# One-hot ring depth, DVE slot order of one-hots, scan and pick, narrower per-edge scalars, and the repacked SBUF area

A Trainium2 kernel in raw Bass, reviewed for correctness before it was run.

## The reference

~~~python
import numpy as np
import jax
import jax.numpy as jnp
def _softmax(x, axis=-1):
    return jax.nn.softmax(x, axis=axis)
def _gelu(x):
    return jax.nn.gelu(x, approximate=True)
def _silu(x):
    return jax.nn.silu(x)
def _sigmoid(x):
    return jax.nn.sigmoid(x)
def _layernorm(x, axis=-1, eps=1e-05):
    m = jnp.mean(x, axis=axis, keepdims=True)
    v = jnp.var(x, axis=axis, keepdims=True)
    return (x - m) / jnp.sqrt(v + eps)
def _scatter_add(tgt, idx, src, axis=0):
    return tgt.at[idx].add(src)
def _segment_sum(src, seg, n):
    return jax.ops.segment_sum(src, seg, n)
kernel_name = 'mk_gnn_resnorm_d2_gnn_r32_619fd0'
def setup_inputs(seed: int=0):
    np.random.seed(seed)
    _w = jnp.asarray
    def _rec_inputs():
        import jax
        import jax.numpy as jnp
        _gk = jax.random.key(seed)
        x = -0.000202 + 1 * jax.random.normal(jax.random.fold_in(_gk, 1), (3125, 128), jnp.float32)
        src = jax.random.randint(jax.random.fold_in(_gk, 2), (100000,), 0, 3125, jnp.int32)
        dst = jax.random.randint(jax.random.fold_in(_gk, 3), (100000,), 0, 3125, jnp.int32)
        _o = jnp.argsort(dst, stable=True)
        src = src[_o]
        dst = dst[_o]
        edge_weight = jax.random.uniform(jax.random.fold_in(_gk, 13), (100000,), jnp.float32, 0.0, 1)
        return (x, src, dst, edge_weight)
    x, src, dst, edge_weight = _rec_inputs()
    def _L0_gnn_setup():
        import jax, jax.numpy as jnp
        import numpy as np
        N_NODES = 50000
        N_EDGES = 25000
        HID = 128
        key = jax.random.key(seed)
        ks = jax.random.split(key, 10)
        s_msg = 1.0 / np.sqrt(2 * HID + 1)
        s_u1 = 1.0 / np.sqrt(2 * HID)
        s_u2 = 1.0 / np.sqrt(HID)
        return {'z': jax.random.normal(ks[0], (N_NODES, HID), dtype=jnp.float32), 'edge_weight': jax.random.uniform(ks[1], (N_EDGES,), dtype=jnp.float32), 'edge_src': jax.random.randint(ks[2], (N_EDGES,), 0, N_NODES), 'edge_dst': jax.random.randint(ks[3], (N_EDGES,), 0, N_NODES), 'Wm': jax.random.normal(ks[4], (2 * HID + 1, HID), dtype=jnp.float32) * s_msg, 'bm': jax.random.normal(ks[5], (HID,), dtype=jnp.float32) * s_msg, 'W1': jax.random.normal(ks[6], (2 * HID, HID), dtype=jnp.float32) * s_u1, 'b1': jax.random.normal(ks[7], (HID,), dtype=jnp.float32) * s_u1, 'W2': jax.random.normal(ks[8], (HID, HID), dtype=jnp.float32) * s_u2, 'b2': jax.random.normal(ks[9], (HID,), dtype=jnp.float32) * s_u2}
    _L0_gnn_all = _L0_gnn_setup()
    _L0_gnn_in = {k: v for k, v in _L0_gnn_all.items() if k in ('Wm', 'bm', 'W1', 'b1', 'W2', 'b2')}
    del _L0_gnn_all
    def _L1_gnn_setup():
        import jax, jax.numpy as jnp
        import numpy as np
        N_NODES = 50000
        N_EDGES = 25000
        IN_CH, HID_CH, OUT_CH = (128, 256, 128)
        def _glorot(key, shape):
            fan_in, fan_out = (shape[1], shape[0])
            lim = float(np.sqrt(6.0 / (fan_in + fan_out)))
            return jax.random.uniform(key, shape, jnp.float32, -lim, lim)
        def _sage_conv(x, src, dst, Wl, bl, Wr, n_nodes):
            msg = x[src]
            agg = jax.ops.segment_sum(msg, dst, num_segments=n_nodes)
            deg = jax.ops.segment_sum(jnp.ones((src.shape[0],), x.dtype), dst, num_segments=n_nodes)
            mean = agg / jnp.maximum(deg, 1.0)[:, None]
            return mean @ Wl.T + bl + x @ Wr.T
        key = jax.random.key(seed)
        ks = jax.random.split(key, 8)
        x = jax.random.normal(ks[0], (N_NODES, IN_CH), jnp.float32)
        edge_index = jax.random.randint(ks[1], (2, N_EDGES), 0, N_NODES, jnp.int64)
        return {'x': x, 'edge_index': edge_index, 'W1l': _glorot(ks[2], (HID_CH, IN_CH)), 'b1l': jnp.zeros((HID_CH,), jnp.float32), 'W1r': _glorot(ks[3], (HID_CH, IN_CH)), 'W2l': _glorot(ks[4], (OUT_CH, HID_CH)), 'b2l': jnp.zeros((OUT_CH,), jnp.float32), 'W2r': _glorot(ks[5], (OUT_CH, HID_CH))}
    _L1_gnn_all = _L1_gnn_setup()
    _L1_gnn_in = {k: v for k, v in _L1_gnn_all.items() if k in ('W1l', 'b1l', 'W1r', 'W2l', 'b2l', 'W2r')}
    del _L1_gnn_all
    return {'x': x, 'src': src, 'dst': dst, 'edge_weight': edge_weight, 'L0_gnn_Wm': _L0_gnn_in['Wm'], 'L0_gnn_bm': _L0_gnn_in['bm'], 'L0_gnn_W1': _L0_gnn_in['W1'], 'L0_gnn_b1': _L0_gnn_in['b1'], 'L0_gnn_W2': _L0_gnn_in['W2'], 'L0_gnn_b2': _L0_gnn_in['b2'], 'L1_gnn_W1l': _L1_gnn_in['W1l'], 'L1_gnn_b1l': _L1_gnn_in['b1l'], 'L1_gnn_W1r': _L1_gnn_in['W1r'], 'L1_gnn_W2l': _L1_gnn_in['W2l'], 'L1_gnn_b2l': _L1_gnn_in['b2l'], 'L1_gnn_W2r': _L1_gnn_in['W2r']}
def reference(x, src, dst, edge_weight, L0_gnn_Wm, L0_gnn_bm, L0_gnn_W1, L0_gnn_b1, L0_gnn_W2, L0_gnn_b2, L1_gnn_W1l, L1_gnn_b1l, L1_gnn_W1r, L1_gnn_W2l, L1_gnn_b2l, L1_gnn_W2r):
    import jax
    import jax.numpy as jnp
    def _L0_gnn_ref(z, edge_weight, edge_src, edge_dst, Wm, bm, W1, b1, W2, b2):
        import jax, jax.numpy as jnp
        import numpy as np
        N_NODES = 50000
        N_EDGES = 25000
        HID = 128
        n, H = z.shape
        Wd, Ws, ww = (Wm[:H], Wm[H:2 * H], Wm[2 * H])
        msgs = z[edge_dst] @ Wd + z[edge_src] @ Ws + edge_weight[:, None] * ww[None, :] + bm
        agg = jax.ops.segment_max(msgs, edge_dst, num_segments=n)
        deg = jax.ops.segment_sum(jnp.ones_like(edge_weight), edge_dst, num_segments=n)
        agg = jnp.where(deg[:, None] > 0, agg, jnp.zeros((), dtype=z.dtype))
        W1a, W1b = (W1[:H], W1[H:])
        hidden = jax.nn.relu(z @ W1a + agg @ W1b + b1)
        return hidden @ W2 + b2
    def _L1_gnn_ref(x, edge_index, W1l, b1l, W1r, W2l, b2l, W2r):
        import jax, jax.numpy as jnp
        import numpy as np
        N_NODES = 50000
        N_EDGES = 25000
        IN_CH, HID_CH, OUT_CH = (128, 256, 128)
        def _glorot(key, shape):
            fan_in, fan_out = (shape[1], shape[0])
            lim = float(np.sqrt(6.0 / (fan_in + fan_out)))
            return jax.random.uniform(key, shape, jnp.float32, -lim, lim)
        def _sage_conv(x, src, dst, Wl, bl, Wr, n_nodes):
            msg = x[src]
            agg = jax.ops.segment_sum(msg, dst, num_segments=n_nodes)
            deg = jax.ops.segment_sum(jnp.ones((src.shape[0],), x.dtype), dst, num_segments=n_nodes)
            mean = agg / jnp.maximum(deg, 1.0)[:, None]
            return mean @ Wl.T + bl + x @ Wr.T
        src, dst = (edge_index[0], edge_index[1])
        n = x.shape[0]
        h = _sage_conv(x, src, dst, W1l, b1l, W1r, n)
        h = jax.nn.relu(h)
        out = _sage_conv(h, src, dst, W2l, b2l, W2r, n)
        return out
    edge_index = jnp.stack([src, dst])
    x = _layernorm(x + _L0_gnn_ref(x, edge_weight, src, dst, L0_gnn_Wm, L0_gnn_bm, L0_gnn_W1, L0_gnn_b1, L0_gnn_W2, L0_gnn_b2), axis=-1)
    x = _layernorm(x + _L1_gnn_ref(x, edge_index, L1_gnn_W1l, L1_gnn_b1l, L1_gnn_W1r, L1_gnn_W2l, L1_gnn_b2l, L1_gnn_W2r), axis=-1)
    return x
_drawn_inputs = setup_inputs
def setup_inputs(seed=0):
    import zlib
    import numpy as np
    out = dict(_drawn_inputs(seed))
    spreads = {'L1_gnn_b1l': (0.0, 0.1), 'L1_gnn_b2l': (0.0, 0.1)}
    factors = {'edge_weight': 8.0}
    for name, (base, spread) in spreads.items():
        noise = np.random.default_rng([zlib.crc32(name.encode()), seed]).standard_normal(out[name].shape)
        drawn = base * np.exp(spread * noise) if base else spread * noise
        out[name] = jnp.asarray(drawn.astype(out[name].dtype))
    for name, factor in factors.items():
        out[name] = (out[name] * factor).astype(out[name].dtype)
    return out
~~~

## The kernel before

This version passed the check below.

Parts that the change does not touch are left out, as marked.

~~~python
import concourse.bass as bass
from concourse import mybir
from contextlib import ExitStack
P = 128
N = 3125
F = 128
HID2 = 256
E = 100000
NT = -(-N // P)
LASTN = N - (NT - 1) * P
SB = 256
NS = -(-E // SB)
LASTE = E - (NS - 1) * SB
NG = -(-NS // 2)
BB = -(-NS // P)
BLAST = NS - (BB - 1) * P
EW = 2 * NG * SB
W = 13
COLS = NT * W
AW = N + W
AWORDS = NT * AW // 2
HR = 4
GR = 4
RAW = 5
MR = 2
WR = 2
RC = 16
XG = 4
NX = -(-NT // XG)
NODST = 4095
BIG = 1.7e38
EPS = 1e-5
SLACK = 32
NBL = -(-N // 512)
LATE = NT - 3
ROWS = 4
LOAD = 8
STEP = -(-P // ROWS)
OWN = tuple(range(STEP + 6, NG - 2, STEP))
MERGED = 22 * P
ORDER = (0, 1, 2, 3, 4, 5, 6)
PAIRS = [(t, min(2, NT - t)) for j in ORDER for t in range(4 * j, min(4 * j + 4, NT), 2)]
PAIR_STARTS = [t for t, m in PAIRS]
SOURCES = [h for t, m in PAIRS for h in range(t, t + m)]
CHUNKS = ((0, 4), (4, 8), (8, 12), (12, 16), (16, 19), (19, 22), (22, NT))
MOST = 18
CR = 8
WIDE = 8
PICKS = ((33, 19), (47, 33), (61, 47), (75, 61), (89, 75), (103, 89), (117, 103), (131, 117), (145, 131))
PICKED = tuple(g for g, _ in PICKS)
SPLITS = ((11, 0, 8), (13, 8, 16), (15, 16, 24), (16, 24, NT))
HOTS = 4
RAWS = 3
ROW = AW // 2
SPARE = 1185
FREE = 2 * SPARE
NODES = "a source node, which is below N"
STARTS = "a superbatch's first destination node, which is below N"
def size(t):
    return LASTN if t == NT - 1 else P
def last_group(t):
    return min(NG - 1, 8 * t + 9)
def turn(t):
    return NG if t == NT - 1 else last_group(t)
def span(j):
    return (512 * j, 512 * j + 512) if j < 5 else (2560, MERGED) if j == 5 else (MERGED, N)
# ... lines 67 to 72 left out
def plan():
    made = []
    for p in range(4):
        s = 32 * p + 38
        for q in range(p):
            made.append((s, p, 4 * q, 4 * q + 4, True))
            s += 2
        s = max(s, 32 * p + 49)
        for j in range(p + 1):
            made.append((s, j, 4 * p, 4 * p + 4, j == 0))
            s += 2
    for j in range(4):
        made.append((162 + j, j, 16, 18, j == 0))
    for q in range(4):
        made.append((166 + 2 * q, 4, 4 * q, 4 * q + 4, True))
    for j in range(4):
        made.append((177 + j, j, 18, 20, j == 0))
    made.append((181, 4, 16, 20, True))
    for n, q in enumerate((4, 0, 1, 2, 3)):
        made.append((183 + n, 5, 4 * q, 4 * q + 4, n > 0))
    for j in range(6):
        made.append((190 + j, j, 20, LATE, j == 0))
    return made
PIECES = plan()
LOADS = [c for c, p in enumerate(PIECES) if p[4]]
DEGREES = [(32 * p + 61 + i, p, 9 * i, min(9 * i + 9, NT)) for p in range(4) for i in range(3)]
DEGREES += [(174, 4, 0, 8), (175, 4, 8, 16), (176, 4, 16, NT), (188, 5, 0, NT), (NG + 3, 6, 0, NT)]
DEGREE_SLOTS = [k for k, _, _, h1 in DEGREES if h1 == NT]
DRAIN = ((NG + 2, 0, 4), (NG + 5, 4, 8), (NG + 6, 8, 12), (NG + 8, 12, 18), (NG + 9, 18, LATE))
def landings(g):
    return sum(0 if i in PICKED else 4 - (i in OWN) for i in range(g % GR, g + 1, GR))
def hots(k):
    return [(i, h) for i, (g, a) in enumerate(PICKS) if a <= k < g
            for h in range(NT * (k - a) // (g - a), NT * (k - a + 1) // (g - a))]
def supers(g):
    return range(2 * g, min(2 * g + 2, NS))
def edges(g):
    return len(supers(g)) * SB
def gnn_kernel(nc, x, src, dst, w, Wm, bm, W1, b1, W2, b2, W1lT, b1l, W1rT, W2lT, b2l, W2rT, out):
    f32, i32, bf16, f16, f32r = mybir.dt.float32, mybir.dt.int32, mybir.dt.bfloat16, mybir.dt.float16, mybir.dt.float32r
    ALU, ACT = mybir.AluOpType, mybir.ActivationFunctionType
    def dram(name, shape, dt=f32):
        return nc.dram_tensor(name, shape, dt, kind="Internal").ap()
# ... lines 116 to 127 left out
    with ctx:
        def sb(name, shape, dt=f32):
            return ctx.enter_context(nc.sbuf_tensor(name, shape, dt))
        def sem(name):
            return ctx.enter_context(nc.semaphore(name))
        def carve(base, *shapes):
            at, views = 0, []
            for dt, *dims in shapes:
                words = 1
                for d in dims:
                    words *= d
                words = -(-words // 2) if dt in (bf16, f16) else words
                v = base[:, at:at + words]
                v = v if dt == f32 else v.bitcast(dt)
# ... lines 142 to 156 left out
        ones_b = sb("ones_b", [P, P], bf16)
        first_n = sb("first_n", [P, 8], i32)
        eps = sb("eps", [P, 1])
        large = sb("large", [P, 1], i32)
        cols = sb("cols", [P, 5])
        b2_c = sb("b2_c", [P, F])
# ... lines 163 to 174 left out
        (xin, xT, zs_s, dst_i, src_i, w_s, dst_f, src_f, hi_i, hi_f, lo_f, rel, key_f, ends_f, key3_f, key2_f, res,
         wp_s, mask_s, io_i, num_i, num_f, dn_i, dn_f, bad, over, wd, wdT, ww_row, ww_res, ww_p, none_s, count_e, all_i) = carve(
            adj_w,
            (f32, NT, F), (f32, NT * P), (f32, NT, F),
            (i32, BB, SB), (i32, BB, SB), (f32, BB, SB), (f32, BB, SB), (f32, BB, SB), (i32, BB, SB), (f32, BB, SB),
            (f32, BB, SB), (f32, BB, SB), (f32, BB, SB), (f32, BB, SB), (f32, BB, SB), (f32, BB, P), (f32, BB, SB),
            (bf16, 3, BB, SB), (bf16, BB, SB),
            (i32, 512), (i32, BB), (f32, BB), (i32, BB), (f32, BB), (f32, 6, BB), (f32, 5), (f32, F), (f32, F),
            (f32, F), (f32, F), (bf16, 3, F), (bf16, 2), (f32, BB), (i32, NT))
        high_at, low_at = ROW - 2 * F, ROW - F
        zs_raw = adj_w.rearrange("p (h n) -> p h n", n=ROW)[:, :, low_at:ROW]
        zs_r = [nc.alloc_sbuf_tensor_at(f"zs_r{n}", [P, (h1 - h0) * ROW], f32r, offset=adj_at + 4 * h0 * ROW)[:, :]
                .rearrange("p (h n) -> p h n", n=ROW) for n, (_, h0, h1) in enumerate(SPLITS)]
        zs_high = [z[:, :, high_at:low_at] for z in zs_r]
        zs_low = [z[:, :, low_at:ROW] for z in zs_r]
        def spare(row, rows):
            return adj_w.rearrange("p (h n) -> p h n", n=ROW)[:, row:row + rows, SPARE:SPARE + P]
        keys = [spare(4 * i, 4) for i in range(2)]
        hot_r = [nc.alloc_sbuf_tensor_at(f"hot_r{i}", [P, 4 * ROW], f32r, offset=adj_at + 32 * ((ROW * (8 + 4 * i) + SPARE) // 8))[:, :]
                 .rearrange("p (h n) -> p h n", n=ROW)[:, :, 0:P] for i in range(HOTS)]
        AREA = 15776
        area_at = -(-nc.sbuf_base // 32) * 32
        area = sb("area", [P, AREA])
        (aggT, xr0, xTt, _, tmp, hT, pt, zr, xr1, edge,
         src_n, lo_n, key_n, key3_n, key2_n, gring, hot_l, hot_d, hot_x, S, St, mask, sel, i_key, i_hi, i_rel, quad, raw_w) = carve(
            area,
            (f32, AW), (f32, F), (f32, P), (bf16, P), (f32, P), (f32, P), (bf16, 3, F), (f32, 2, P), (f32, P), (bf16, WR, 512),
            (i32, 2, NS), (f32, 2, NS), (f32, 2, NS), (bf16, 2, 2 * NG), (bf16, NS + 1),
            (f32, GR * 4, F),
            (bf16, HR, 2, P), (bf16, HR, 2, COLS), (bf16, HR, NT + 1),
            (f32, 2, 512), (f32, 512), (bf16, MR, 512), (f32, 2, 2, 2, W),
            (f16, COLS + 1), (bf16, NT + 1), (bf16, W + 1), (bf16, 4, 3 * F), (f32, 1024))
        raw_l = raw_w.rearrange("p (a b) -> p a b", b=512)
        far = [aggT[:, FREE + 256 * i:FREE + 256 * i + 256].bitcast(bf16).rearrange("p (a e) -> p a e", e=P) for i in range(RAWS)]
        quads = quad, raw_w[:, 0:6 * F].bitcast(bf16).rearrange("p (a b) -> p a b", b=3 * F)
        own = raw_w[:, 6 * F:8 * F].rearrange("p (a f) -> p a f", f=F)
        ws = quad.rearrange("p a b -> p (a b)").bitcast(f32)[:, 0:F]
        def raw(g):
            return aggT[:, 512 * g:512 * g + 512] if g < 3 else raw_l[:, g - 3, :]
        wp9 = edge[0:9]
        d0_r = edge[64:65].bitcast(i32).rearrange("p a b -> p (a b)")
        own_r = edge[96:97].bitcast(i32)
        def strips(j):
            a, b = span(j)
            n = 3 if j == 6 else 4
            return n, (b - a) // n
        def degree_rows(j):
            if j < 4:
                at = 24 * ROW + (SPARE if j < 3 else ROW - P)
                return adj_w[:, at:at + P]
            at = 6 * F if j == 5 else 7 * F
            return raw_w[:, at:at + F]
        (_, x1_0, b2b, _, w1l, w2_0, gparts, late, zrT, hB, w2_1, sc_0, sc_1, x1_1) = carve(
            area,
            (f32, AW), (f32, 2, 2, F), (f32, F), (f32, 512), (f32, HID2), (f32, HID2),
            (bf16, NT, 3 * F), (bf16, NT - 20, 3 * F), (f32, 2, 512), (f32, 2, 2, 512), (f32, HID2), (f32, 512),
            (f32, 512), (f32, 2, 2, F))
        G_AT = AW + 5 * F + 512 + 2 * HID2
        RING_AT = G_AT + NT * 3 * F // 2
# ... lines 234 to 256 left out
        def hid(t):
            return hT_last if t == NT - 1 else hT
        (_, ev0, yv0, st2, mv2, sd2, rs2) = carve(
            area, (f32, (NT - MOST) * 2 * F + 8), (f32, 512), (f32, 4, F), (f32, 2, 4, 6), (f32, 2, 4, 2), (f32, 2, 4), (f32, 2, 4))
        (_, yv1, ev1) = carve(area, (f32, G_AT - 2 * HID2 - 512), (f32, 4, F), (f32, 512))
        ev, yv = (ev0, ev1), (yv0, yv1)
        def rx(j):
            return (x1_0, x1_1)[j % 2].rearrange("p a b f -> p (a b) f")
        (q_idx, q_mask, q_wp, q_on, q_rows, q_S, q_carry, q_out, node_i, node, q_dst_i, q_dst, q_junk, q_acc, q_cnt, q_has, q_scl,
         q_end, q_e, q_x, q_xT, q_a, q_aT, q_h, q_y, q_o, q_r, q_wd, q_w1l, q_w2l, q_w2r, q_bm, q_b2l, q_one) = carve(
            adj_w,
            (i32, 2), (bf16, SB), (bf16, SB), (f32, SB), (f32, 2, F), (f32, SB), (f32, 1), (f32, 2, P), (i32, NT), (f32, NT),
            (i32, SB), (f32, SB), (f32, 2 * NT, SB), (f32, 2, NT), (f32, 2, NT), (f32, NT), (f32, NT),
            (i32, NT), (f32, F), (f32, F), (f32, P), (f32, F), (f32, P), (f32, 2, P), (f32, F), (f32, F), (f32, F),
            (f32, F), (f32, HID2), (f32, 2, F), (f32, 2, F), (f32, F), (f32, F), (f32, P))
        bank = [ctx.enter_context(nc.psum_tensor(f"bank{i}", [P, 512], f32)) for i in range(8)]
# ... lines 273 to 300 left out
        t_ps, scanned, sT_ps, st_sb = sem("t_ps"), sem("scanned"), sem("sT_ps"), sem("st_sb")
        made, picked, ae_ps, ae_sb = sem("made"), sem("picked"), sem("ae_ps"), sem("ae_sb")
        l_xr, xr_ps, xr_sb = [sem(f"l_xr{i}") for i in range(2)], sem("xr_ps"), sem("xr_sb")
        deg_ps, deg_sb, scale_sb, scale_st = (sem(n) for n in ("deg_ps", "deg_sb", "scale_sb", "scale_st"))
# ... lines 305 to 324 left out
        IN, LANDED = 96, 32
        PE_RUN, ACT_RUN, DVE_RUN = 2 * NS, NS, 3 * NS + 1
        PE_TILE, ACT_TILE, DVE_TILE = (5, 3, 0), (4, 2, 1), (7, 2, 5)
        DVE_COUNT = 3 * NS + 5
# ... lines 329 to 341 left out
        def tiled(table, t, m):
            return table[t * P:(t + m) * P, :].rearrange("(t p) f -> p t f", p=P)
        def slots(k, off):
            return k - off if 0 <= k - off < NG else None
        def tiles(k, off, late=0):
# ... lines 347 to 349 left out
        SLOTS = NG + 5 + 17
# ... lines 351 to 362 left out
        LAST = len(CHUNKS)
        @block.sync
        def _(sp):
# ... lines 366 to 409 left out
            def load_edges(g):
                n, i = edges(g), g % MR
                if g >= MR:
                    sp.wait_ge(scanned, g - MR + 1)
                sp.dma_start(mask[:, i, 0:n], mask_d[0:1, 512 * g:512 * g + n].broadcast_to([P, n])).then_inc(l_mask[i], 16)
                if g >= WR:
                    sp.wait_ge(t_ps, g - WR + 1)
# ... lines 417 to 424 left out
            def usual():
# ... lines 426 to 467 left out
                def load_key(i):
# ... lines 469 to 471 left out
                    row = src[512 * g:512 * g + 512].rearrange("(o a e) -> o a e", o=1, e=P)
                    sp.dma_start(keys[i % 2].bitcast(i32), row.broadcast_to([P, 4, P])).then_inc(l_key, 16)
                def load_sources():
                    sp.wait_ge(wc_sb, 1)
# ... lines 476 to 479 left out
                for k in range(NG + 5):
# ... lines 481 to 496 left out
                    for n, c in enumerate(LOADS):
                        if PIECES[c][0] - 1 == k:
                            load_quad(n, len([t for t in range(NT) if turn(t) + 12 <= k]))
                sp.wait_ge(made, NS)
                sp.wait_ge(picked, NG)
                sp.wait_ge(t_ps, NG)
                sp.wait_ge(x1_st, 32 * 20)
                for i, (a, b) in enumerate(((0, 8), (8, 16), (16, 20))):
                    sp.dma_start(gparts[:, a:b, :], tiled(parts_d, a, b - a)).then_inc(l_parts[i], 16)
                sp.wait_ge(ae_ps, NS)
                sp.wait_ge(ae_sb, NS)
                sp.wait_ge(x1_st, 32 * (NT - 2))
# ... lines 509 to 666 left out
        def _(act):
# ... lines 668 to 716 left out
            act.wait_ge(nat_T, 7)
            nc.scalar.copy(key2_n[:, 0:NS], bank[0][:, 0:NS]).then_inc(nat_sb, 1)
            copy_raw(2)
            act.wait_ge(wd_T, 1)
# ... lines 721 to 729 left out
            def usual():
                starts = []
                def adjacent(g):
                    for s in supers(g):
# ... lines 734 to 737 left out
                        at = starts[s % RC]
                        act.wait_ge(ae_ps, s + 1)
                        if s:
                            act.wait_ge(ae_sb, s)
                        nc.scalar.copy(adj[:, :, bass.ds(at, W)], A_BANK[s % 2][:, 0:COLS].rearrange("p (h w) -> p h w", w=W))
                        nc.scalar.copy(aggT[:, bass.ds(at, W)], A_BANK[s % 2][:, 384:384 + W]).then_inc(ae_sb, 1)
                def messages(g):
                    n = edges(g)
                    act.wait_ge(sT_ps, g + 1)
                    nc.scalar.copy(St[:, 0:n], S_BANK[:, 0:n]).then_inc(st_sb, 1)
                def copy_xr(t):
                    act.wait_ge(xr_ps, t + 1)
# ... lines 750 to 777 left out
                def key_to_float(i):
                    act.wait_ge(l_key, 16 * (i + 1))
                    nc.scalar.copy(keys[i % 2], keys[i % 2].bitcast(i32)).then_inc(key_float, 1)
                def distance(i, h):
                    u = NT * i + h
# ... lines 783 to 897 left out
        def _(pool):
# ... lines 899 to 905 left out
            def gathers(g):
# ... lines 907 to 914 left out
                for s in supers(g):
                    for u in range(1 if g in OWN and s % 2 else 2):
                        pool.indirect_dma_start(gring[:, g % GR * 4 + s % 2 * 2 + u, :], None, x if g < RAW else zs_d[0:N, :],
                                                bass.IndirectOffsetOnAxis(ap=first_n[:, 2 * s + u:2 * s + u + 1] if g < 2 else src_n[:, u, s:s + 1], axis=0)).then_inc(landed[g % GR], 16)
            for g in range(RAW):
                gathers(g)
# ... lines 921 to 938 left out
            def general():
# ... lines 940 to 953 left out
                def ends(q, free):
                    for t in range(NT):
                        if t:
                            pool.wait_ge(q_dve, free(t))
                        pool.indirect_dma_start(q_e[:, :], None, run_d[0:NS * SB, :],
                                                bass.IndirectOffsetOnAxis(ap=q_end[:, t:t + 1], axis=0)).then_inc(q_ends[q], 16)
                runs(0, zs_d[0:N, :])
# ... lines 961 to 970 left out
        def _(dve):
# ... lines 972 to 985 left out
            nc.vector.memset(none_s[:, :], -BIG)
            link(nc.vector.memset(key3_n[:, :, NS:NS + 1], 0.0))
            dve.wait_ge(consts, 1)
            nc.vector.tensor_copy(i_key[:, 0:COLS], io_i[:, 0:COLS])
            nc.vector.tensor_copy(i_hi[:, 0:NT], io_i[:, 1:NT + 1])
            nc.vector.tensor_copy(i_rel[:, 0:W], io_i[:, 1:W + 1])
            nc.vector.tensor_copy(node_c[:, :], all_i[:, :])
            link(nc.vector.tensor_copy(num_f[:, :], num_i[:, :]))
            link(nc.vector.tensor_scalar(num_f[:, :], num_f[:, :], 8.0, -float(SLACK), ALU.mult, ALU.add))
            dve.wait_ge(l_src, 48)
            link(nc.vector.tensor_scalar(hi_i[:, :, :], src_i[:, :, :], 7, None, ALU.logical_shift_right))
            nc.vector.tensor_copy(hi_f[:, :, :], hi_i[:, :, :])
            dve.wait_ge(dst_f_ready, 1)
            link(nc.vector.tensor_tensor(ends_f[:, :, 0:SB - 1], dst_f[:, :, 0:SB - 1], dst_f[:, :, 1:SB], ALU.not_equal))
            dve.wait_ge(src_T, 1)
            for u in range(2):
                last = nc.vector.tensor_copy(src_n[:, u, :], bank[u][:, 0:NS])
            last.then_inc(src_ready, 1)
            dve.wait_ge(l_next, 48)
# ... lines 1005 to 1037 left out
            nc.vector.scalar_tensor_tensor(key3_f[:, :, :], rel[:, :, :], 1.0, ends_f[:, :, :], ALU.add, ALU.mult).then_inc(rows_ready[2], 1)
            rows_out(6)
            link(nc.vector.tensor_tensor(key2_f[:, :, :], dst_f[:, :, P:SB], after.broadcast_to([P, BB, P]), ALU.is_equal))
            nc.vector.scalar_tensor_tensor(key2_f[:, :, :], hi_f[:, :, P:SB], 1.0, key2_f[:, :, :], ALU.add, ALU.mult).then_inc(rows_ready[3], 1)
            middle = dst_f[:, :, P - 1:P]
            nc.vector.tensor_tensor(bad[:, 0, :].unsqueeze(2), after, first, ALU.subtract)
            nc.vector.tensor_tensor(bad[:, 1, :].unsqueeze(2), middle, first, ALU.is_le)
            nc.vector.tensor_tensor(bad[:, 2, :].unsqueeze(2), middle, after, ALU.is_ge)
            nc.vector.tensor_tensor(bad[:, 3, :].unsqueeze(2), first, num_f[:, :].unsqueeze(2), ALU.is_lt)
            nc.vector.scalar_tensor_tensor(bad[:, 5, :].unsqueeze(2), first, 2.0 * SLACK, num_f[:, :].unsqueeze(2), ALU.subtract, ALU.is_gt)
            link(nc.vector.tensor_scalar(over[0:1, 2:3], dst_f[0:1, 0, 0:1], 0.0, None, ALU.is_gt))
            nc.vector.tensor_tensor(bad[:, 4, :], bad[:, 0, :], count_e[:, :], ALU.is_gt)
            link(nc.vector.tensor_scalar(bad[:, 0, :], bad[:, 0, :], float(W - 1), None, ALU.is_gt))
            nc.vector.tensor_reduce(over[:, 0:1], bad[:, :, 0:BB - 1], mybir.AxisListType.XY, ALU.add)
            link(nc.vector.tensor_reduce(over[0:BLAST, 1:2], bad[0:BLAST, :, BB - 1:BB], mybir.AxisListType.XY, ALU.add))
            link(nc.vector.tensor_reduce(over[:, 3:4], over[:, 0:3], mybir.AxisListType.X, ALU.add))
            nc.vector.tensor_scalar(over[:, 3:4], over[:, 3:4], 1.0, None, ALU.min).then_inc(bad_ready, 1)
            dve.wait_ge(bad_ps, 1)
            nc.vector.tensor_copy(large[0:1, 0:1], bank[4][0:1, 0:1]).then_inc(large_ready, 1)
            dve.wait_ge(wc_ps, 1)
            nc.vector.tensor_tensor(c0_c, bank[5][:, 256:257], b1_c, ALU.add)
            nc.vector.tensor_tensor(wc[:, :], bank[5][:, P:2 * P], w1a[:, :], ALU.add).then_inc(wc_sb, 1)
            dve.wait_ge(nat_sb, 7)
            def usual():
                def one_hots(g):
                    for s in supers(g):
                        if s >= HR:
                            dve.wait_ge(ae_ps, s - HR + 2)
                        r = s % HR
                        for u in range(2):
                            nc.vector.tensor_scalar(hot_l[:, r, u, :], i_key[:, 0:P], lo_n[:, u, s:s + 1], None, ALU.is_equal)
                            nc.vector.tensor_scalar(hot_d[:, r, u, :], i_key[:, 0:COLS], key_n[:, u, s:s + 1], None, ALU.is_equal)
                        nc.vector.tensor_scalar(hot_x[:, r, 0:NT], i_hi[:, 0:NT], key2_n[:, s:s + 1], None, ALU.is_equal).then_inc(made, 1)
                def pick(g):
                    if g >= 2:
                        dve.wait_ge(ae_ps, 2 * (g - 1))
                    lasts = key3_n[:, :, 2 * g:2 * g + 2].unsqueeze(3).broadcast_to([P, 2, 2, W])
                    near = i_rel[:, 0:W].unsqueeze(1).unsqueeze(1).broadcast_to([P, 2, 2, W])
                    nc.vector.tensor_tensor(sel[:, g % 2, :, :, :], near, lasts, ALU.is_equal).then_inc(picked, 1)
                def scan(g):
                    n = edges(g)
                    dve.wait_ge(t_ps, g + 1)
                    dve.wait_ge(l_mask[g % MR], 16 * (g // MR + 1))
                    if g:
                        dve.wait_ge(scanned, g)
                    nc.vector.tensor_tensor_scan(S[:, g % 2, 0:n], mask[:, g % MR, 0:n], (G_BANK if g in PICKED else T_BANK[g % 2])[:, 0:n],
                                                 S[:, (g + 1) % 2, 511:512] if g else 0.0, ALU.min, ALU.max).then_inc(scanned, 1)
                def add_piece(c, j, first):
                    a, b = span(j)
                    acc, made_by = aggT[:, a:b], (bank[0] if j == 6 else L_BANK)
                    dve.wait_ge(piece_ps, c + 1)
                    if c:
                        dve.wait_ge(acc_sb, c)
                    if first:
                        nc.vector.tensor_copy(acc, made_by[:, 0:b - a]).then_inc(acc_sb, 1)
                    else:
                        nc.vector.tensor_tensor(acc, made_by[:, 0:b - a], acc, ALU.add).then_inc(acc_sb, 1)
                def degree_row(j):
                    n, w = strips(j)
                    dve.wait_ge(deg_ps, j + 1)
                    if j in (1, 2, 6):
                        dve.wait_ge(scale_st, 16 * j)
                    nc.vector.tensor_scalar(degree_rows(j)[0:32 * n, 0:w], L_BANK[0:32 * n, 0:w], 1.0, None, ALU.max).then_inc(deg_sb, 1)
                def scale_from(j):
                    n, w = strips(j)
# ... lines 1103 to 1112 left out
                    dve.wait_ge(y_sb, t + 1)
                    link(nc.vector.tensor_tensor(y, y, b2_c[0:k, :], ALU.add))
                    link(nc.vector.bn_stats(st[0:k, 0, :], y))
                    nc.vector.bn_aggr(mv[0:k, 0, :], st[0:k, 0, :]).then_inc(var_sb, 1)
                def normed(t):
                    k = size(t)
                    dve.wait_ge(sd_sb, t + 1)
                    link(nc.vector.reciprocal(rs[0:k, 0:1], sd[0:k, 0:1]))
                    nc.vector.tensor_scalar(hid(t)[0:k, :], tmp[0:k, :], mv[0:k, 0, 0:1], rs[0:k, 0:1], ALU.subtract, ALU.mult).then_inc(x1_sb, 1)
                def three_parts(t):
                    k = size(t)
                    p, rest = (pt[0:k] if t < NT - 2 else part(t)[0:k, :].rearrange("p (a f) -> p a f", f=F)), tmp[0:k, :]
                    if t >= NT - 2:
                        dve.wait_ge(ae_ps, NS)
                    dve.wait_ge(x1_sb, t + 1)
                    link(nc.vector.tensor_copy(p[:, 0, :], hid(t)[0:k, :]))
                    link(nc.vector.tensor_tensor(rest, hid(t)[0:k, :], p[:, 0, :], ALU.subtract))
                    link(nc.vector.tensor_copy(p[:, 1, :], rest))
                    nc.vector.tensor_tensor(p[:, 2, :], rest, p[:, 1, :], ALU.subtract).then_inc(parts_sb, 1)
                def low_part(n, h0, h1):
                    dve.wait_ge(zs_high_sb, n + 1)
                    k = size(h0)
                    nc.vector.tensor_tensor(zs_low[n][0:k], zs_raw[0:k, h0:h1, :], zs_high[n][0:k].bitcast(f32), ALU.subtract).then_inc(zs_low_sb, 1)
                for k in range(SLOTS):
                    if k < NG:
                        scan(k)
                    for c, s, j, h0, h1, _ in pieces(k, 1) + pieces(k):
                        if (s if j == 5 else s + (h1 - h0) // 2 - 1) == k:
                            add_piece(c, j, j not in [p[1] for p in PIECES[:c]])
                    if slots(k, 1) is not None:
                        pick(k - 1)
                        one_hots(k - 1)
                    for t in tiles(k, 9):
                        three_parts(t)
                    for t in tiles(k, 8):
                        normed(t)
                    for t in tiles(k, 6):
                        stats(t)
                    if k in DEGREE_SLOTS[:6]:
                        degree_row(DEGREE_SLOTS.index(k))
                    if k - 1 in DEGREE_SLOTS[:6]:
                        scale_from(DEGREE_SLOTS.index(k - 1))
                    for n, (at, h0, h1) in enumerate(SPLITS):
                        if at == k:
                            low_part(n, h0, h1)
                    if k == NG + 10:
                        add_piece(len(PIECES), 6, True)
                        degree_row(6)
                        scale_from(6)
                def mean(i):
                    j = ORDER[i]
                    n = width(j)
                    dve.wait_ge(l1_ps, i + 1)
                    dve.wait_ge(l_sc[i % 2], 16 * (i // 2 + 1))
                    dve.wait_ge(acc_sb, len(PIECES) + 1)
                    m = aggT[:, 512 * j:512 * j + n]
# ... lines 1169 to 1265 left out
            def general():
# ... lines 1267 to 1271 left out
                def run(q, i):
                    at = dve_at(q) + 1
                    dve.wait_ge(q_pe, i * 2 + (pe_at(q) + 1))
                    dve.wait_ge(q_dve, i * 3 + at)
                    nc.vector.tensor_scalar(q_on[:, :], q_mask[:, :], 0.0, None, ALU.is_gt).then_inc(q_dve, 1)
                    dve.wait_ge(q_dve, i * 3 + (at + 1))
                    m, op0, op1 = (q_mask, ALU.min, ALU.max) if q == 0 else (q_on, ALU.mult, ALU.add)
# ... lines 1279 to 1321 left out
                dve.wait_ge(q_dve, at + 1)
                nc.vector.tensor_scalar(q_has[:, :], q_scl[:, :], 1.0, None, ALU.min).then_inc(q_dve, 1)
                dve.wait_ge(q_dve, at + 2)
                nc.vector.tensor_scalar(q_scl[:, :], q_scl[:, :], 1.0, None, ALU.max).then_inc(q_dve, 1)
                dve.wait_ge(q_dve, at + 3)
                nc.vector.reciprocal(q_scl[:, :], q_scl[:, :]).then_inc(q_dve, 1)
                dve.wait_ge(q_dve, at + 4)
                nc.vector.tensor_tensor(q_scl[:, :], q_scl[:, :], q_has[:, :], ALU.mult).then_inc(q_dve, 1)
                for t in range(NT):
# ... lines 1331 to 1335 left out
                    dve.wait_ge(q_dve, at + 1)
                    nc.vector.tensor_scalar(q_a[0:k, :], q_a[0:k, :], q_has[0:k, t:t + 1], None, ALU.mult).then_inc(q_dve, 1)
                    dve.wait_ge(q_pe, pe_now + 5)
                    nc.vector.tensor_tensor(q_y[0:k, :], bank[4][0:k, 0:F], q_x[0:k, :], ALU.add).then_inc(q_dve, 1)
# ... lines 1340 to 1343 left out
                for t in range(NT):
                    k, at, pe_now = size(t), dve_at(2) - NT * 2 + 2 * t, pe_at(1) + PE_RUN + 3 * t
                    dve.wait_ge(q_ends[1], 16 * t + 16)
                    dve.wait_ge(q_tile[1], 48 * t + 16)
                    nc.vector.tensor_scalar(q_a[0:k, :], q_e[0:k, :], q_scl[0:k, t:t + 1], None, ALU.mult).then_inc(q_dve, 1)
                    dve.wait_ge(q_pe, pe_now + 3)
                    nc.vector.tensor_copy(q_o[0:k, :], bank[4][0:k, 0:F])
# ... lines 1351 to 1361 left out
        def _(pe):
# ... lines 1363 to 1399 left out
            def raw_T(g):
# ... lines 1401 to 1404 left out
                for b in range(4):
                    last = nc.tensor.transpose(L_BANK[:, b * P:(b + 1) * P], gring[:, g % GR * 4 + b, :], ident[:, :])
                last.then_inc(raw_ps, 1)
            def rows_T(g):
# ... lines 1409 to 1417 left out
                else:
                    pe.wait_ge(landed[g % GR], 16 * (landings(g) - 4 + n // P))
                    for b in range(n // P):
                        rows = gring[:, g % GR * 4 + b, :]
                        if g in OWN and b == 3:
                            i = OWN.index(g)
# ... lines 1424 to 1441 left out
            raw_T(2)
            pe.wait_ge(zs_sb, NX)
            pe.wait_ge(bad_ready, 1)
            nc.tensor.matmul(bank[4][0:1, 0:1], over[:, 3:4], over[:, 4:5], start=True, stop=True).then_inc(bad_ps, 1)
            pe.wait_ge(l_par, 16 * 10)
            nc.tensor.transpose(bank[5][:, 0:P], wd[:, :], ident[:, :]).then_inc(wd_T, 1)
            pe.wait_ge(wd_sb, 1)
            nc.tensor.matmul(bank[5][:, P:2 * P], wdT[:, :], w1b[:, :], start=True, stop=True)
            nc.tensor.matmul(bank[5][:, 2 * P:2 * P + 1], w1b[:, :], bm_c, start=True, stop=True).then_inc(wc_ps, 1)
            pe.wait_ge(nat_sb, 7)
            pe.wait_ge(wc_sb, 1)
            pe.wait_ge(large_ready, 1)
            pe.wait_ge(l_ww, 64)
            rows_T(0)
            rows_T(1)
            raw_T(3)
            def usual():
                def products(g):
                    n = edges(g)
                    pe.wait_ge(scanned, g + 1)
                    for b in range(n // P):
                        last = nc.tensor.transpose(S_BANK[:, b * P:(b + 1) * P], S[:, g % 2, b * P:(b + 1) * P], ident[:, :])
                    last.then_inc(sT_ps, 1)
                def adjacent(g):
                    pe.wait_ge(made, supers(g)[-1] + 1)
                    for s in supers(g):
                        o, r, q = A_BANK[s % 2], s % HR, (s - 1) % HR
                        if s >= 2:
                            pe.wait_ge(ae_sb, s - 1)
                        for u in range(2):
                            last = nc.tensor.matmul(o[:, 0:COLS], hot_l[:, r, u, :], hot_d[:, r, u, :], start=u == 0,
                                                    stop=u == 1 and s == 0)
                        if s:
                            last = nc.tensor.matmul(o[:, 0:COLS].rearrange("p (h w) -> p h w", w=W)[:, :, 0], hot_l[:, q, 1, :],
                                                    hot_x[:, q, 0:NT], start=False, stop=True)
                    pe.wait_ge(st_sb, g + 1)
                    for s in supers(g):
                        o = A_BANK[s % 2]
                        for u in range(2):
                            b = s % 2 * 2 + u
                            last = nc.tensor.matmul(o[:, 384:384 + WIDE * W].rearrange("p (n w) -> p n w", w=W), St[:, b * P:(b + 1) * P],
                                                    sel[:, g % 2, u, s % 2, :].unsqueeze(1).broadcast_to([P, WIDE, W]),
                                                    start=u == 0, stop=u == 1)
                        last.then_inc(ae_ps, 1)
                def x_turned(t):
                    k = size(t)
                    pe.wait_ge(l_xr[t % 2], 16 * (t // 2 + 1))
                    if t:
                        pe.wait_ge(xr_sb, t)
                        pe.wait_ge(y_sb, min(t, NT - 2))
                    if t == NT - 2:
                        pe.wait_ge(scanned, PICKED[-1] + 1)
                    nc.tensor.transpose(x_bank(t)[:, 0:k], x_rows(t)[0:k, :], ident[0:k, 0:k]).then_inc(xr_ps, 1)
                def degree(j, h0, h1):
                    a, b = span(j)
                    if h0 == 0:
                        pe.wait_ge(ae_sb, NS if j == 6 else supers(last_group(b // P - 1))[-1] + 1)
                        pe.wait_ge(acc_sb, len([p for p in PIECES if p[0] < DEGREE_SLOTS[j]]))
                    n, w = strips(j)
                    for h in range(h0, h1):
# ... lines 1502 to 1506 left out
                def values(t):
                    k = size(t)
                    pe.wait_ge(xr_sb, t + 1)
                    pe.wait_ge(ae_sb, supers(last_group(t))[-1] + 1)
                    if t:
                        pe.wait_ge(y_sb, t)
# ... lines 1513 to 1544 left out
                def half_piece(c, j, h0, h1, at):
                    n = len([i for i in LOADS if i <= c]) - 1
                    if at == h0:
                        pe.wait_ge(l_quad[n % 2], 16 * (n // 2 + 1))
                        pe.wait_ge(ae_sb, supers(last_group(span(j)[1] // P - 1))[-1] + 1)
                        if c:
                            pe.wait_ge(acc_sb, c)
# ... lines 1552 to 1558 left out
                def pick_rows(i, h):
# ... lines 1560 to 1566 left out
                    for part_of in (zs_high[at], zs_low[at]):
                        last = nc.tensor.matmul(G_BANK.rearrange("p (a e) -> p a e", e=P), part_of[0:n, h - SPLITS[at][1], :], hot_r[u % HOTS][0:n],
                                                start=h == 0 and part_of is zs_high[at], stop=False)
                    last.then_inc(hot_used, 1)
                def drain_piece(h0, h1):
# ... lines 1572 to 1585 left out
                for k in range(SLOTS):
# ... lines 1587 to 1616 left out
                    for at, h0, h1 in DRAIN:
                        if at == k:
                            if h0 == 0:
                                pe.wait_ge(ae_sb, NS)
                                pe.wait_ge(scanned, NG)
                            drain_piece(h0, h1)
                    if k == NG + 10:
# ... lines 1624 to 1741 left out
_INS = ["x", "src", "dst", "edge_weight", "L0_gnn_Wm", "L0_gnn_bm", "L0_gnn_W1", "L0_gnn_b1", "L0_gnn_W2", "L0_gnn_b2",
        "L1_gnn_W1l", "L1_gnn_b1l", "L1_gnn_W1r", "L1_gnn_W2l", "L1_gnn_b2l", "L1_gnn_W2r"]
_TRANSPOSED = ["L1_gnn_W1l", "L1_gnn_W1r", "L1_gnn_W2l", "L1_gnn_W2r"]
def kernel(**inputs):
# ... lines 1746 to 1751 left out
    for name in _INS:
# ... lines 1753 to 1755 left out
        args.append(nc.dram_tensor(f"in_{name}_dram", a.shape, _mybir.dt.from_np(a.dtype), kind="ExternalInput").ap())
    args.append(nc.dram_tensor("out_0_dram", (N, F), _mybir.dt.float32, kind="ExternalOutput").ap())
# ... lines 1758 to 1761 left out
~~~

## The change

The change takes the one-hot building off the critical path of each slot. The Vector engine now makes the one-hots of group k-1 before it scans group k, and the Tensor engine starts each superbatch's adjacency matmuls as soon as that superbatch's one-hots exist. The ring grows from four to five entries so that this earlier write rarely waits. Space for it comes from holding `lo_n` and `key_n` as f16, and a 316-word filler keeps `raw_w` at its old offset.

~~~diff
--- before.py
+++ after.py
@@ -18,9 +18,9 @@
 W = 13
 COLS = NT * W
 AW = N + W
 AWORDS = NT * AW // 2
-HR = 4
+HR = 5
 GR = 4
 RAW = 5
 MR = 2
 WR = 2
@@ -195,16 +195,16 @@
         AREA = 15776
         area_at = -(-nc.sbuf_base // 32) * 32
         area = sb("area", [P, AREA])
         (aggT, xr0, xTt, _, tmp, hT, pt, zr, xr1, edge,
-         src_n, lo_n, key_n, key3_n, key2_n, gring, hot_l, hot_d, hot_x, S, St, mask, sel, i_key, i_hi, i_rel, quad, raw_w) = carve(
+         src_n, lo_n, key_n, key3_n, key2_n, gring, hot_l, hot_d, hot_x, S, St, mask, sel, i_key, i_hi, i_rel, quad, _, raw_w) = carve(
             area,
             (f32, AW), (f32, F), (f32, P), (bf16, P), (f32, P), (f32, P), (bf16, 3, F), (f32, 2, P), (f32, P), (bf16, WR, 512),
-            (i32, 2, NS), (f32, 2, NS), (f32, 2, NS), (bf16, 2, 2 * NG), (bf16, NS + 1),
+            (i32, 2, NS), (f16, 2, NS), (f16, 2, NS), (bf16, 2, 2 * NG), (bf16, NS + 1),
             (f32, GR * 4, F),
             (bf16, HR, 2, P), (bf16, HR, 2, COLS), (bf16, HR, NT + 1),
             (f32, 2, 512), (f32, 512), (bf16, MR, 512), (f32, 2, 2, 2, W),
-            (f16, COLS + 1), (bf16, NT + 1), (bf16, W + 1), (bf16, 4, 3 * F), (f32, 1024))
+            (f16, COLS + 1), (bf16, NT + 1), (bf16, W + 1), (bf16, 4, 3 * F), (f32, 316), (f32, 1024))
         raw_l = raw_w.rearrange("p (a b) -> p a b", b=512)
         far = [aggT[:, FREE + 256 * i:FREE + 256 * i + 256].bitcast(bf16).rearrange("p (a e) -> p a e", e=P) for i in range(RAWS)]
         quads = quad, raw_w[:, 0:6 * F].bitcast(bf16).rearrange("p (a b) -> p a b", b=3 * F)
         own = raw_w[:, 6 * F:8 * F].rearrange("p (a f) -> p a f", f=F)
@@ -1058,17 +1058,16 @@
             nc.vector.tensor_tensor(c0_c, bank[5][:, 256:257], b1_c, ALU.add)
             nc.vector.tensor_tensor(wc[:, :], bank[5][:, P:2 * P], w1a[:, :], ALU.add).then_inc(wc_sb, 1)
             dve.wait_ge(nat_sb, 7)
             def usual():
-                def one_hots(g):
-                    for s in supers(g):
-                        if s >= HR:
-                            dve.wait_ge(ae_ps, s - HR + 2)
-                        r = s % HR
-                        for u in range(2):
-                            nc.vector.tensor_scalar(hot_l[:, r, u, :], i_key[:, 0:P], lo_n[:, u, s:s + 1], None, ALU.is_equal)
-                            nc.vector.tensor_scalar(hot_d[:, r, u, :], i_key[:, 0:COLS], key_n[:, u, s:s + 1], None, ALU.is_equal)
-                        nc.vector.tensor_scalar(hot_x[:, r, 0:NT], i_hi[:, 0:NT], key2_n[:, s:s + 1], None, ALU.is_equal).then_inc(made, 1)
+                def one_hots(s):
+                    if s >= HR:
+                        dve.wait_ge(ae_ps, s - HR + 2)
+                    r = s % HR
+                    for u in range(2):
+                        nc.vector.tensor_scalar(hot_l[:, r, u, :], i_key[:, 0:P], lo_n[:, u, s:s + 1], None, ALU.is_equal)
+                        nc.vector.tensor_scalar(hot_d[:, r, u, :], i_key[:, 0:COLS], key_n[:, u, s:s + 1], None, ALU.is_equal)
+                    nc.vector.tensor_scalar(hot_x[:, r, 0:NT], i_hi[:, 0:NT], key2_n[:, s:s + 1], None, ALU.is_equal).then_inc(made, 1)
                 def pick(g):
                     if g >= 2:
                         dve.wait_ge(ae_ps, 2 * (g - 1))
                     lasts = key3_n[:, :, 2 * g:2 * g + 2].unsqueeze(3).broadcast_to([P, 2, 2, W])
@@ -1133,16 +1132,18 @@
                     dve.wait_ge(zs_high_sb, n + 1)
                     k = size(h0)
                     nc.vector.tensor_tensor(zs_low[n][0:k], zs_raw[0:k, h0:h1, :], zs_high[n][0:k].bitcast(f32), ALU.subtract).then_inc(zs_low_sb, 1)
                 for k in range(SLOTS):
+                    if slots(k, 1) is not None:
+                        for s in supers(k - 1):
+                            one_hots(s)
                     if k < NG:
                         scan(k)
                     for c, s, j, h0, h1, _ in pieces(k, 1) + pieces(k):
                         if (s if j == 5 else s + (h1 - h0) // 2 - 1) == k:
                             add_piece(c, j, j not in [p[1] for p in PIECES[:c]])
                     if slots(k, 1) is not None:
                         pick(k - 1)
-                        one_hots(k - 1)
                     for t in tiles(k, 9):
                         three_parts(t)
                     for t in tiles(k, 8):
                         normed(t)
@@ -1462,19 +1463,20 @@
                     for b in range(n // P):
                         last = nc.tensor.transpose(S_BANK[:, b * P:(b + 1) * P], S[:, g % 2, b * P:(b + 1) * P], ident[:, :])
                     last.then_inc(sT_ps, 1)
                 def adjacent(g):
-                    pe.wait_ge(made, supers(g)[-1] + 1)
                     for s in supers(g):
                         o, r, q = A_BANK[s % 2], s % HR, (s - 1) % HR
+                        pe.wait_ge(made, s + 1)
                         if s >= 2:
                             pe.wait_ge(ae_sb, s - 1)
                         for u in range(2):
                             last = nc.tensor.matmul(o[:, 0:COLS], hot_l[:, r, u, :], hot_d[:, r, u, :], start=u == 0,
                                                     stop=u == 1 and s == 0)
                         if s:
                             last = nc.tensor.matmul(o[:, 0:COLS].rearrange("p (h w) -> p h w", w=W)[:, :, 0], hot_l[:, q, 1, :],
                                                     hot_x[:, q, 0:NT], start=False, stop=True)
+                    pe.wait_ge(picked, g + 1)
                     pe.wait_ge(st_sb, g + 1)
                     for s in supers(g):
                         o = A_BANK[s % 2]
                         for u in range(2):
~~~

## The check

The check is the build for the chip, then a run in the instruction-level simulator with its race detector on. The run must end, and the outputs must be finite and agree with the reference within bounds. The ways it can end:

A. it passes
B. a data race: two accesses to the same memory (SBUF, PSUM or DRAM) that nothing orders, a PSUM bank conflict among them
C. a semaphore race: a wait that different increments can meet, or an increment or clear that is not ordered with a wait and can change what the wait sees
D. deadlock or hang: instructions wait on each other for ever, whether the build finds the cycle, the simulator stops, or the run times out
E. NaN or inf turns up in an output or on the way
F. wrong values: finite, but they differ from the reference by more than the check allows
G. a read of memory that was never written or still holds another tile's data, or an access out of bounds
H. the build refuses the kernel: no space, an operand or instruction that the hardware rules do not allow, or a check of the builder such as low-precision accumulation
I. the chip stops the program with an error

## The review, before the run

**One-hot ring (hot_l, hot_d, hot_x).** DVE writes entry s%5. PE reads it for s, and reads it again as `q` for s+1. The previous owner, s-5, is therefore last read by superbatch s-4, whose `ae_ps` increment brings the count to s-3. The wait is `s - HR + 2` = s-3, which is exact. PE now waits `made, s + 1` per superbatch, and that also covers `q`.

**sel.** `made` used to follow `pick` in DVE order, so it covered `sel`. Now `pick(k - 1)` comes after the one-hots, so `made` no longer proves it. The new `pe.wait_ge(picked, g + 1)` stands before the matmuls that read `sel`. The reuse wait `2 * (g - 1)` is unchanged and right for two buffers.

**Deadlock.**
- In slot k the one-hots wait for at most ae_ps 2k-4, the end of adjacent(k-3), before scan(k) and the pieces.
- The old code in slot k-1 already waited for 2k-5, the first increment of the same adjacent(k-3). No wait lies between that increment and the second one.
- So adjacent(k-3) cannot need anything DVE does in slot k.
- The `picked` wait needs pick(g) in slot g+1 after scan(g+1), which the old `made` wait also implied.
- Totals: `made` reaches 391 and `picked` 196, both by slot 196. Group 195 holds one superbatch.

**Area layout.**
- lo_n and key_n save 782 words. The ring adds 128 + 325 + 13 = 466. The difference is 316, the filler, so raw_w stays at 14751 and the area ends at 15775 of 15776.
- Everything from key_n to quad moves, so the late overlays meet new neighbours.

New ranges: gring 6954–9002, hot_l 9002–9642, hot_d 9642–11267, hot_x to 11332, S to 12356, St to 12868, mask to 13380, sel to 13484, i_key to 13647, i_hi and i_rel to 13667, quad to 14435.

- gparts 0..19 ends at 8642, inside gring. The load waits for `made`, `picked` and `t_ps`, which cover the scalars and gring. Safe.
- gparts 20..24 and late (8642–10562) now meet hot_l and hot_d. The SP waits `ae_ps, NS` before what follows, and `three_parts` waits the same for the last two tiles.
- zrT (10562–11586) now meets hot_x and S. It already covered the hot_d entry of superbatch 390, so its writer had to follow ae_ps 391. By then S is turned and hot_x read.
- hB (11586–13634) now meets sel and i_key. It already covered St, last read under ae_ps 391.
- w2_1 (13634–13890) now meets quad. It used to cover all of sel, so it already followed ae_ps 391. The last load into `quad` is n=20 of 0..21, read at slot 187, earlier in PE order than adjacent(195).
- sc_0 and sc_1 overlap only quad, filler and raw_w; quad and raw_w they met before.

**Dtypes.** The low source part is at most 127, and valid keys are below COLS = 325. f16 holds integers exactly to 2048. Padding destinations of 4095 give keys that should stay far above 324 even if rounded. The Trainium skill's "VectorE: DVE Perf Modes" page allows pointer scalars of any 1-, 2- or 4-byte dtype, and `key2_n` was already a bf16 scalar. Row u=1 starts at byte 782, which is element aligned. The visible fill of a sibling array is `nc.scalar.copy` from PSUM, which casts.

**PSUM.** A_BANK reuse still waits `ae_sb, s - 1`, and each accumulation group is closed before the `picked` wait. Bank use is unchanged.

**Least trust.** The overlay views built from `G_AT` and `RING_AT` in the lines left out deserve the least trust, notably anything in 9002–9602. That range was gring and is now hot_l, so a guard on `t_ps` alone would no longer do. The visible users wait for ae_ps NS. Last-tile values depend on ae_sb 391.

Chances: A 87%, B 5%, C 1%, D 2%, E 1%, F 1%, G 1%, H 2%, I 0%.

Forecast: A.

## The result

The version passed the check. It also gave the right result on a Trainium2 chip.

## An earlier try

An earlier version of this change failed with a data race:

~~~text
RaceCondition: Single-core race (core 0)
READ(area) without proper synchronization with prior op WRITE(area) which is DVE instruction #75, but this READ is only synchronized with DVE instructions through #73.
Prior Instruction I-19187 : DVE TensorTensor out=[dt.float32@area_set+13380:[[15776, 128], [1, 52]]] in=[dt.bfloat16@area_set+27320:[[31552, 128], [0, 2], [0, 2], [1, 13]], dt.bfloat16@area_set+12732:[[31552, 128], [392, 2], [1, 2], [0, 13]]] op=AluOpType.is_equal  update:S[picked]++1
Current Instruction I-24777 :  PE Matmult wait:S[st_sb]>=1 out=[dt.float32@bank4_set+384:[[512, 128], [1, 104]]] in=[dt.float32@area_set+13380:[[15776, 128], [0, 8], [1, 13]], dt.float32@area_set+12356:[[15776, 128], [1, 128]]] start_tensor_calc=True stop_tensor_calc=False tile_size=(128, 128) tile_position=(0, 0) 
~~~

From that version to this one:

~~~diff
--- before.py
+++ after.py
@@ -190,26 +190,26 @@
         def spare(row, rows):
             return adj_w.rearrange("p (h n) -> p h n", n=ROW)[:, row:row + rows, SPARE:SPARE + P]
         keys = [spare(4 * i, 4) for i in range(2)]
         hot_r = [nc.alloc_sbuf_tensor_at(f"hot_r{i}", [P, 4 * ROW], f32r, offset=adj_at + 32 * ((ROW * (8 + 4 * i) + SPARE) // 8))[:, :]
                  .rearrange("p (h n) -> p h n", n=ROW)[:, :, 0:P] for i in range(HOTS)]
         AREA = 15776
         area_at = -(-nc.sbuf_base // 32) * 32
         area = sb("area", [P, AREA])
         (aggT, xr0, xTt, _, tmp, hT, pt, zr, xr1, edge,
-         src_n, lo_n, key_n, key3_n, key2_n, gring, hot_l, hot_d, hot_x, S, St, mask, sel, i_key, i_hi, i_rel, quad, raw_w) = carve(
+         src_n, lo_n, key_n, key3_n, key2_n, gring, hot_l, hot_d, hot_x, S, St, mask, sel, i_key, i_hi, i_rel, quad, _, raw_w) = carve(
             area,
             (f32, AW), (f32, F), (f32, P), (bf16, P), (f32, P), (f32, P), (bf16, 3, F), (f32, 2, P), (f32, P), (bf16, WR, 512),
             (i32, 2, NS), (f16, 2, NS), (f16, 2, NS), (bf16, 2, 2 * NG), (bf16, NS + 1),
             (f32, GR * 4, F),
             (bf16, HR, 2, P), (bf16, HR, 2, COLS), (bf16, HR, NT + 1),
             (f32, 2, 512), (f32, 512), (bf16, MR, 512), (f32, 2, 2, 2, W),
-            (f16, COLS + 1), (bf16, NT + 1), (bf16, W + 1), (bf16, 4, 3 * F), (f32, 1024))
+            (f16, COLS + 1), (bf16, NT + 1), (bf16, W + 1), (bf16, 4, 3 * F), (f32, 316), (f32, 1024))
         raw_l = raw_w.rearrange("p (a b) -> p a b", b=512)
         far = [aggT[:, FREE + 256 * i:FREE + 256 * i + 256].bitcast(bf16).rearrange("p (a e) -> p a e", e=P) for i in range(RAWS)]
         quads = quad, raw_w[:, 0:6 * F].bitcast(bf16).rearrange("p (a b) -> p a b", b=3 * F)
         own = raw_w[:, 6 * F:8 * F].rearrange("p (a f) -> p a f", f=F)
         ws = quad.rearrange("p a b -> p (a b)").bitcast(f32)[:, 0:F]
         def raw(g):
             return aggT[:, 512 * g:512 * g + 512] if g < 3 else raw_l[:, g - 3, :]
         wp9 = edge[0:9]
         d0_r = edge[64:65].bitcast(i32).rearrange("p a b -> p (a b)")
@@ -1469,18 +1469,19 @@
                         pe.wait_ge(made, s + 1)
                         if s >= 2:
                             pe.wait_ge(ae_sb, s - 1)
                         for u in range(2):
                             last = nc.tensor.matmul(o[:, 0:COLS], hot_l[:, r, u, :], hot_d[:, r, u, :], start=u == 0,
                                                     stop=u == 1 and s == 0)
                         if s:
                             last = nc.tensor.matmul(o[:, 0:COLS].rearrange("p (h w) -> p h w", w=W)[:, :, 0], hot_l[:, q, 1, :],
                                                     hot_x[:, q, 0:NT], start=False, stop=True)
+                    pe.wait_ge(picked, g + 1)
                     pe.wait_ge(st_sb, g + 1)
                     for s in supers(g):
                         o = A_BANK[s % 2]
                         for u in range(2):
                             b = s % 2 * 2 + u
                             last = nc.tensor.matmul(o[:, 384:384 + WIDE * W].rearrange("p (n w) -> p n w", w=W), St[:, b * P:(b + 1) * P],
                                                     sel[:, g % 2, u, s % 2, :].unsqueeze(1).broadcast_to([P, WIDE, W]),
                                                     start=u == 0, stop=u == 1)
                         last.then_inc(ae_ps, 1)
~~~

## Which parts matter

Each of these was run through the same check:

- the change without its part at lines 22 to 22 (from `HR = 4`) of the kernel before: failed with a data race ("RaceCondition: Single-core race (core 0) / WRITE(area) without proper synchronization with prior op READ(area) that updates scale_st to 112, but this WRITE only waited on scale_st >= 96. Both are SDMA packets (numbered per (queue, engine) ring, over the whole run, in the order their producers registered them): prior is packets on HWDGE queue of SP (qSPDynamicHW) engines 0,1,2 (#1229 on engine 0); current is packets on HWDGE queue of SP (qSPDynamicHW) engines 0,1,2,3,4,5,6,7,8,9,10,11,12,13,14,15 (#1233 on engine 0): the two DMAs spray these bytes over th")
- the change without its part at lines 206 to 1070 (from `(f16, COLS + 1), (bf16, NT + 1), (bf16, W + 1), (bf16, 4, 3 * F), (f32`) of the kernel before: was refused by the build ("ValueError: not enough values to unpack (expected 29, got 28) /   line 1761, in kernel: gnn_kernel(nc, *args) /   line 198, in gnn_kernel: (aggT, xr0, xTt, _, tmp, hT, pt, zr, xr1, edge,")
- the change without its part at lines 1466 to 1477 (from `pe.wait_ge(made, supers(g)[-1] + 1)`) of the kernel before: failed with a data race ("RaceCondition: Single-core race (core 0) / READ(area) without proper synchronization with prior op WRITE(area) which is DVE instruction #75, but this READ is only synchronized with DVE instructions through #73. / Prior Instruction I-19187 : DVE TensorTensor out=[dt.float32@area_set+13380:[[15776, 128], [1, 52]]] in=[dt.bfloat16@area_set+27320:[[31552, 128], [0, 2], [0, 2], [1, 13]], dt.bfloat16@area_set+12732:[[31552, 128], [392, 2], [1, 2], [0, 13]]] op=AluOpType.is_equal  update:S[picked]++1")

## Why

**`sel` and the reordered DVE stream.** DVE writes `sel` in `pick` and PE reads it in the second loop of `adjacent`. In the old slot order `pick(k - 1)` ran before the one-hots, so a wait on `made` also covered `sel`. The one-hots now come first, then `scan(k)`, then `pick(k - 1)`, so a group's `made` no longer covers that group's `sel`. `pe.wait_ge(picked, g + 1)` orders the two.

The earlier try, without that line, decides this. The race names the `picked` write at word 13380 against a PE matmul waiting on `st_sb>=1`, which is group 0. In slot 1 the code gives ten one-hot instructions, one scan, then the pick. Being covered through #73 but not #75 fits a wait that ends at the last `hot_x`. Leaving out the whole PE part, so that PE again waits for the whole group's `made` at the top, gave the same race.

**The one-hot ring.** Superbatch s overwrites the entry of s-5, last read as `q` by s-4. The wait `s - HR + 2` is s-3, the `ae_ps` count that s-4 leaves. PE's `pe.wait_ge(made, s + 1)` covers entry s and, by DVE order, the previous entry.

**No deadlock.** In slot k the one-hots wait for at most `ae_ps` 2k-4, the end of `adjacent(k - 3)`. That group needs `picked` k-2, given in slot k-2, which comes earlier in DVE order.

**The area layout.** One ring entry costs 128 + 325 + 13 = 466 words. The f16 scalars return 782, and the filler takes the remaining 316, so `raw_w` keeps word 14751. The addresses in the race text (13380, 12356, 12732/2 = 6366 and 27320/2 = 13660) match this count for `sel`, `St`, `key3_n` and `i_rel`.

That offset matters because `degree_rows` places rows 5 and 6 at `raw_w` words 768 to 1024, which is 15519 to 15775. The late overlay's last view, `x1_1`, covers 14914 to 15426, so the rows lie past it.

With `HR = 4` and everything else kept, `raw_w` falls to 14285 and row 6 to 15181–15309, inside `x1_1`. That run failed: a write to `area` waited only for `scale_st` 96 while a read raising it to 112 was unordered. At 16 per store, 112 is the seventh store, row 6. Its engines 0, 1, 2 fit the three strips of `strips(6)`. The failure is therefore best explained by the moved addresses, not by ring depth. The SP lines that issue the two DMAs are left out, so naming `x1_1` as the target is an inference from addresses.

In the earlier try `raw_w` stood at 14435 and row 6 at 15331–15459, still partly inside `x1_1`. The only race reported there is the one on `sel`, and `picked` without the filler was not run.

**f16 scalars.** Source low parts are at most 127 and valid keys are below 325, both exact in f16. The passing values agree. No run isolates this.

**Not settled.** The refusal with 28 values for 29 names shows only that the name list and the shape list must change together; it stops before any instruction order is tested. `HR = 4` with a filler of 782 words, which would test the depth alone, was not run. Nothing printed shows whether the `general` path was exercised, or whether the change is faster.

## On a chip

The stated result on a Trainium2 chip closes the question of right values for the inputs used, and the skill page "DVE: scalar operands, raw-bit mode, write accounting and state across instructions" reports fp16 pointer scalars as probed bit-exact on trn2. What stays open is other inputs, the fallback path, and whether the earlier one-hots shorten the slot. Nothing shown settles those.

## The review in hindsight

The forecast was right. The deciding step was the `sel` paragraph: "`made` no longer proves it. The new `pe.wait_ge(picked, g + 1)` stands before the matmuls that read `sel`." The earlier try and the run without the PE part both failed exactly there. The word counts were also right; four addresses in the race text confirm them as far as `i_rel`.

One gap is real. The review treated the filler as bookkeeping: "The difference is 316, the filler, so raw_w stays at 14751". It was enough for the forecast that the offset did not move. It never set `degree_rows` at 15519–15775 against `x1_1` at 14914–15426, though both views are printed, so it did not say what the filler protects. The `HR = 4` run raced on the seventh `scale_st` store, which fits degree row 6. The least-trusted place it chose, words 9002 to 9602, is named in no message printed here.

## What to carry to other kernels

When instructions of one engine are reordered, list what each semaphore used to prove by program order alone; whatever moved behind the increment must be covered by another wait, as `sel` needed `picked`. When buffers in a hand-carved area change size, recompute the offset of every view against every later overlay of the same memory, also for views whose own size did not change. A filler that looks like waste may be what keeps two lifetimes apart: with the ring one entry shorter and the filler left as it was, a DMA race appeared.
